# A change to a kernel

A Trainium2 kernel in Tile for eight cores. Each change is traced through the code before it is run; then its result is given, and at the end why.

## The inputs

From the reference program:

~~~python
kernel_name = 'mk_seq_postln_d1_jaxref_r8_77414c'
~~~

The reference program's inputs, by name, type and shape, before any split over the cores:

~~~text
L0_attn_x: bfloat16 [2, 1024, 128]
L0_attn_wq: bfloat16 [128, 128]
L0_attn_bq: bfloat16 [128]
L0_attn_wk: bfloat16 [128, 128]
L0_attn_bk: bfloat16 [128]
L0_attn_wv: bfloat16 [128, 128]
L0_attn_bv: bfloat16 [128]
L0_attn_wo: bfloat16 [128, 128]
L0_attn_bo: bfloat16 [128]
L0_ffn_w1_w: bfloat16 [512, 128]
L0_ffn_w1_s: bfloat16 [512]
L0_ffn_w2_w: bfloat16 [512, 128]
L0_ffn_w2_s: bfloat16 [512]
L0_ffn_h1_w: bfloat16 [512, 512]
L0_ffn_h1_s: bfloat16 [512]
L0_ffn_h2_w: bfloat16 [512, 512]
L0_ffn_h2_s: bfloat16 [512]
L0_ffn_w3_w: bfloat16 [128, 512]
L0_ffn_w3_s: bfloat16 [128]
~~~

## The kernel

This version passes the check below.

~~~python
import math
from concourse import bass, mybir
from concourse.libnrt import PhysicalAddress, get_dma_mask_from_physical, logical_to_physical_core_id
BF = mybir.dt.bfloat16
F32 = mybir.dt.float32
I32 = mybir.dt.int32
ALU = mybir.AluOpType
ACT = mybir.ActivationFunctionType
ET = mybir.EngineType
def input_shard_spec():
    return {"L0_attn_x": ("core_a", None, None)}
def kernel(tc, ins, outs):
    nc = tc.nc
    out = outs[0]
    x = ins["L0_attn_x"]
    nc.scalar.preload_act_table_set("exp_and_others")
    with (
        tc.sbuf_pool(name="w", bufs=1) as wp,
        tc.sbuf_pool(name="pp", bufs=6) as ppool,
        tc.psum_pool(name="misc", bufs=1) as psm,
    ):
        xn = wp.tile([128, 8, 128], BF, name="xn")
        wqkvo = wp.tile([128, 4, 128], BF, name="wqkvo")
        bcol = wp.tile([128, 4], BF, name="bcol")
        bo = wp.tile([1, 128], BF, name="bo")
        wn = {n: wp.tile([128, 4, ci], BF, name="n_" + n) for n, ci in (("w1", 128), ("w2", 128), ("h1", 512), ("h2", 512))}
        wn["w3"] = wp.tile([128, 1, 512], BF, name="n_w3")
        scl = wp.tile([128, 5, 4], BF, name="scl")
        def ld_attn_w(eng, i, n):
            eng.dma_start(out=wqkvo[:, i, :], in_=ins["L0_attn_" + n][:, :])
        def ld_ffn(eng, n):
            eng.dma_start(out=wn[n][:], in_=ins[f"L0_ffn_{n}_w"][:, :].rearrange("(p c) i -> p c i", c=wn[n].shape[1]))
        def ld_scl(eng, i, n):
            if n == "w3":
                eng.dma_start(out=scl[:, 4, 0:1], in_=ins["L0_ffn_w3_s"][:].unsqueeze(1))
            else:
                eng.dma_start(out=scl[:, i, :], in_=ins[f"L0_ffn_{n}_s"][:].rearrange("(p c) -> p c", c=4))
        def ld_b(eng, i, n):
            eng.dma_start(out=bcol[:, i : i + 1], in_=ins["L0_attn_" + n][:].unsqueeze(1))
        xv = x[0].rearrange("(p c) d -> p c d", c=8)
        for hf in range(2):
            nc.sync.dma_start(out=xn[:, 4 * hf : 4 * hf + 4, :], in_=xv[:, 4 * hf : 4 * hf + 4, :])
        ld_attn_w(nc.sync, 0, "wq")
        ld_attn_w(nc.sync, 1, "wk")
        ld_b(nc.sync, 0, "bq")
        ld_b(nc.sync, 1, "bk")
        ld_attn_w(nc.sync, 2, "wv")
        ld_attn_w(nc.sync, 3, "wo")
        ld_ffn(nc.sync, "h1")
        ld_scl(nc.sync, 2, "h1")
        ld_ffn(nc.sync, "w1")
        ld_scl(nc.sync, 0, "w1")
        ld_ffn(nc.sync, "w2")
        ld_scl(nc.sync, 1, "w2")
        ld_ffn(nc.sync, "h2")
        ld_scl(nc.sync, 3, "h2")
        ld_ffn(nc.sync, "w3")
        ld_scl(nc.sync, 4, "w3")
        ld_b(nc.sync, 2, "bv")
        nc.sync.dma_start(out=bo[:], in_=ins["L0_attn_bo"][:].unsqueeze(0))
        ident = wp.tile([128, 128], BF, name="ident")
        nc.gpsimd.memset(ident[:], 1.0)
        nc.gpsimd.affine_select(out=ident[:], in_=ident[:], compare_op=ALU.is_equal, fill=0.0, base=0, pattern=[[-1, 128]], channel_multiplier=1)
        mask = wp.tile([128, 16], F32, name="mask")
        nc.gpsimd.memset(mask[:], 0.25)
        nc.gpsimd.affine_select(out=mask[:], in_=mask[:], compare_op=ALU.is_ge, fill=0.0, base=0, pattern=[[-8, 16]], channel_multiplier=1)
        nc.gpsimd.affine_select(out=mask[:], in_=mask[:], compare_op=ALU.is_ge, fill=0.0, base=7, pattern=[[8, 16]], channel_multiplier=-1)
        ones = wp.tile([1, 128], BF, name="ones")
        nc.gpsimd.memset(ones[:], 1.0)
        xT = wp.tile([128, 8, 128], BF, name="xT")
        wT = wp.tile([128, 4, 128], BF, name="wT")
        kT = wp.tile([128, 8, 128], BF, name="kT")
        qs = wp.tile([128, 2, 128], BF, name="qs")
        qm = wp.tile([128, 2, 16, 128], BF, name="qm")
        v1 = wp.tile([128, 8, 16, 9], BF, name="v1")
        xqT = wp.tile([128, 2, 128], BF, name="xqT")
        bvb = wp.tile([128, 128], BF, name="bvb")
        zt = wp.tile([128, 512], BF, name="zt")
        nc.vector.memset(zt[:], 0.0)
        nc.vector.memset(v1[:, :, :, 8], 1.0)
        nc.vector.memset(bvb[:], 1.0)
        ws = {n: wp.tile(list(wn[n].shape), BF, name="s_" + n) for n in wn}
        wt = {n: wp.tile([128, nb, 128], BF, name="t_" + n) for n, nb in (("w1", 4), ("w2", 4), ("h1", 16), ("h2", 16), ("w3", 4))}
        si = {"w1": 0, "w2": 1, "h1": 2, "h2": 3, "w3": 4}
        def scale_w(eng, n, c):
            if n == "w2":
                eng.tensor_scalar(ws[n][:, c, :], wn[n][:, c, :], scl[:, si[n], c : c + 1], 0.5, ALU.mult, ALU.mult)
            else:
                eng.tensor_scalar(ws[n][:, c, :], wn[n][:, c, :], scl[:, si[n], c : c + 1], None, ALU.mult)
        sched = tc.manual_schedule(engines={ET.PE, ET.Activation, ET.DVE})
        with sched:
            pid = nc.tensor.partition_id()
            qoff = nc.tensor.snap((pid % 4) * 32)
            def warm(ps, n):
                for _ in range(n):
                    nc.tensor.matmul(ps, lhsT=zt[:, 0:128], rhs=zt[:], start=True, stop=True)
            with tc.psum_pool(name="ps0", bufs=1, reuse_waits="tile") as ps0:
                vps = [ps0.tile([128, 4, 128], F32, name="vps1")]
                xps = [ps0.tile([128, 4, 128], BF, name=f"xps{i}") for i in range(2)]
                qps = ps0.tile([128, 256], F32, name="qps")
                kps = [ps0.tile([128, 4, 128], F32, name=f"kps{i}") for i in range(2)]
                vps.insert(0, ps0.tile([128, 4, 128], F32, name="vps0"))
                wps = psm.tile([128, 4, 128], BF, name="m")
                warm(vps[1][:].rearrange("p c d -> p (c d)"), 6)
                for c in range(4):
                    nc.tensor.transpose(xps[0][:, c, :], xn[:, c, :], ident[:])
                nc.vector.tensor_copy(xT[:, 0:4, :], xps[0][:])
                for c in range(4):
                    nc.tensor.transpose(xps[1][:, c, :], xn[:, 4 + c, :], ident[:])
                nc.scalar.copy(xT[:, 4:8, :], xps[1][:])
                for i in range(2):
                    nc.tensor.transpose(wps[:, i, :], wqkvo[:, i, :], ident[:])
                nc.vector.tensor_copy(wT[:, 0:2, :], wps[:, 0:2, :])
                dyn = xT[:, :, bass.ds(qoff, 32)].rearrange("d c p -> d p c")
                nc.tensor.matmul(qps[:], lhsT=wT[:, 0, :], rhs=dyn, start=True, stop=True)
                nc.tensor.matmul(kps[0][:], lhsT=wT[:, 1, :], rhs=xT[:, 0:4, :], start=True, stop=True)
                nc.tensor.matmul(kps[1][:], lhsT=wT[:, 1, :], rhs=xT[:, 4:8, :], start=True, stop=True)
                def mk_qm(b, h):
                    nc.vector.tensor_scalar(qm[:, b, h, :], qs[:, b, :], mask[:, h : h + 1], None, ALU.mult)
                nc.vector.tensor_scalar(qs[:, 0, :], qps[:, 0:128], bcol[:, 0:1], None, ALU.add)
                nc.scalar.activation(kT[:, 0:2, :], kps[0][:, 0:2, :], ACT.Identity, bias=bcol[:, 1:2])
                for h in range(4, 8):
                    nc.scalar.mul(qm[:, 0, h, :], qs[:, 0, :], mask[:, h : h + 1])
                for h in (0, 1, 2, 3, 8, 9, 10, 11, 12, 13, 14, 15):
                    mk_qm(0, h)
                nc.tensor.transpose(wps[:, 2, :], wqkvo[:, 2, :], ident[:])
                nc.vector.tensor_scalar(kT[:, 2:4, :], kps[0][:, 2:4, :], bcol[:, 1:2], None, ALU.add)
                nc.vector.tensor_copy(wT[:, 2, :], wps[:, 2, :])
                nc.vector.tensor_scalar(kT[:, 4:8, :], kps[1][:], bcol[:, 1:2], None, ALU.add)
                nc.vector.tensor_scalar(qs[:, 1, :], qps[:, 128:256], bcol[:, 0:1], None, ALU.add)
                def v_proj(hf):
                    for c in range(4):
                        nc.tensor.matmul(vps[hf][:, c, :], lhsT=xT[:, 4 * hf + c, :], rhs=wT[:, 2, :], start=True, stop=True)
                    nc.vector.tensor_copy(
                        v1[:, 4 * hf : 4 * hf + 4, :, 0:8], vps[hf][:].rearrange("p c (h e) -> p c h e", e=8)
                    )
                v_proj(0)
                v_proj(1)
            for n in ("w1", "w2", "w3"):
                for c in range(wn[n].shape[1]):
                    scale_w(nc.gpsimd, n, c)
            attn = wp.tile([128, 2, 128], BF, name="attn")
            attnT = wp.tile([128, 2, 128], BF, name="attnT")
            x1 = wp.tile([128, 2, 128], BF, name="x1")
            x1T = wp.tile([128, 2, 128], BF, name="x1T")
            h0 = wp.tile([128, 2, 4, 128], BF, name="h0")
            h1 = wp.tile([128, 2, 4, 128], BF, name="h1")
            h2 = wp.tile([128, 2, 4, 128], BF, name="h2")
            y_out = [wp.tile([128, 128], BF, name=f"y{b}") for b in range(2)]
            def normalise(b, av):
                rec = wp.tile([128, 16], F32, name=f"rec{b}")
                nc.vector.reciprocal(rec[:], av[:, b, :, 8])
                nc.vector.tensor_tensor(
                    attn[:, b, :].rearrange("p (h e) -> p h e", e=8),
                    av[:, b, :, 0:8],
                    rec[:].unsqueeze(2).to_broadcast([128, 16, 8]),
                    ALU.mult,
                )
            def transp(src, dst, ps):
                nc.tensor.transpose(ps[:, 0:128], src, ident[:])
                nc.vector.tensor_copy(dst, ps[:, 0:128])
            def oproj(b, ps):
                r = ps[:, 0:128]
                nc.tensor.matmul(r, lhsT=xqT[:, b, :], rhs=ident[:], start=True, stop=False)
                nc.tensor.matmul(r, lhsT=ones[:], rhs=bo[:], start=False, stop=False)
                nc.tensor.matmul(r, lhsT=bvb[:], rhs=wT[:, 3, :], start=False, stop=False)
            def oproj2(b, ps):
                nc.tensor.matmul(ps[:, 0:128], lhsT=attnT[:, b, :], rhs=wT[:, 3, :], start=False, stop=True)
            def layernorm(src, dst, tag):
                st = wp.tile([128, 6], F32, name="st" + tag)
                mv = wp.tile([128, 2], F32, name="mv" + tag)
                nc.vector.bn_stats(st[:], src)
                nc.vector.bn_aggr(mv[:], st[:])
                v = wp.tile([128, 1], F32, name="ve" + tag)
                y = wp.tile([128, 1], F32, name="y" + tag)
                t = wp.tile([128, 1], F32, name="t" + tag)
                nc.vector.tensor_scalar(v[:], mv[:, 1:2], 1e-5, -0.5, ALU.add, ALU.mult)
                nc.vector.tensor_scalar(y[:].bitcast(I32), v[:].bitcast(I32), 1, None, ALU.logical_shift_right)
                nc.vector.tensor_scalar(
                    y[:].bitcast(I32), y[:].bitcast(I32), -1.0, float(0x5F3759DF + 0x40000000 - 0x00400000), ALU.mult, ALU.add
                )
                for _ in range(2):
                    nc.vector.scalar_tensor_tensor(t[:], y[:], v[:], y[:], ALU.mult, ALU.mult)
                    nc.vector.scalar_tensor_tensor(y[:], t[:], 1.5, y[:], ALU.add, ALU.mult)
                nc.vector.tensor_scalar(dst, src, mv[:, 0:1], y[:], ALU.subtract, ALU.mult)
            def ffn_in(b, hf, pa, pb):
                for c in range(2):
                    nc.tensor.matmul(pa[:, c, :], lhsT=wt["w1"][:, 2 * hf + c, :], rhs=x1T[:, b, :], start=True, stop=True)
                for c in range(2):
                    nc.tensor.matmul(pb[:, c, :], lhsT=wt["w2"][:, 2 * hf + c, :], rhs=x1T[:, b, :], start=True, stop=True)
            def ffn_glu(b, hf, pa, pb):
                th = wp.tile([128, 2, 128], BF, name=f"th{b}{hf}")
                u = wp.tile([128, 2, 128], BF, name=f"u{b}{hf}")
                g = wp.tile([128, 2, 128], BF, name=f"g{b}{hf}")
                nc.scalar.activation(th[:], pa, ACT.Tanh, scale=0.5)
                nc.vector.tensor_copy(g[:], pb)
                nc.vector.tensor_tensor(u[:], pa, g[:], ALU.mult)
                nc.vector.scalar_tensor_tensor(h0[:, b, 2 * hf : 2 * hf + 2, :], th[:], 1.0, u[:], ALU.add, ALU.mult)
            def ffn_mm(b, n, src, ps, cs=range(4)):
                for c in cs:
                    for i in range(4):
                        nc.tensor.matmul(ps[:, c, :], lhsT=wt[n][:, c * 4 + i, :], rhs=src[:, b, i, :], start=(i == 0), stop=(i == 3))
            def ffn_out(b, ps):
                r = ps[:, 0:128]
                nc.tensor.matmul(r, lhsT=x1T[:, b, :], rhs=ident[:], start=True, stop=False)
                for i in range(4):
                    nc.tensor.matmul(r, lhsT=h2[:, b, i, :], rhs=wt["w3"][:, i, :], start=False, stop=(i == 3))
            jobs = []
            for n, no, ni in (("h1", 4, 4), ("w1", 4, 1), ("w2", 4, 1), ("h2", 4, 4), ("w3", 1, 4)):
                jobs += [(n, o, i) for o in range(no) for i in range(ni)]
            def w_transposes(js):
                ps = psm.tile([128, 4, 128], BF, name="m")
                n, o, i = js[0]
                for s, (n_, o_, i_) in enumerate(js):
                    src = ws[n_][:, o_, :] if ws[n_].shape[2] == 128 else ws[n_][:, o_, i_::4]
                    nc.tensor.transpose(ps[:, s, :], src, ident[:])
                at = o if n in ("w1", "w2") else o * 4 + i
                nc.vector.tensor_copy(wt[n][:, at : at + len(js), :], ps[:, 0 : len(js), :])
            with tc.psum_pool(name="psa", bufs=1, reuse_waits="tile") as psa, tc.psum_pool(name="pss", bufs=3, reuse_waits="tile") as pss:
                av = psa.tile([128, 2, 16, 9], F32, name="av")
                s_of, p_of = {}, {}
                def unit(u):
                    b, r = u // 16, u % 16
                    if u < 4:
                        return 0, u % 2, u // 2
                    return b, r // 2, r % 2
                def scores(u):
                    b, kb, hp = unit(u)
                    s = pss.tile([128, 8, 128], F32, name="s")
                    for j in range(2):
                        h = 8 * hp + 4 * j
                        nc.tensor.matmul(s[:, 4 * j : 4 * j + 4, :], lhsT=kT[:, kb, :], rhs=qm[:, b, h : h + 4, :], start=True, stop=True)
                    s_of[u] = s
                def expo(u):
                    p = ppool.tile([128, 8, 128], BF, name="p")
                    nc.scalar.activation(p[:], s_of.pop(u)[:], ACT.Exp)
                    p_of[u] = p
                def avmm(u):
                    b, kb, hp = unit(u)
                    p = p_of.pop(u)
                    for j in range(8):
                        h = 8 * hp + j
                        nc.tensor.matmul(
                            av[:, b, h, :], lhsT=p[:, j, :], rhs=v1[:, kb, h, :],
                            start=(kb == 0 and h == 0), stop=(kb == 7), skip_group_check=True,
                        )
                m = {}
                dve = [("qm", h) for h in range(16)]
                for i, n in ((2, "h1"), (9, "h2")):
                    for c in range(4):
                        dve.insert(i + 2 * c, (n, c))
                for u in range(3):
                    scores(u)
                for u in range(32):
                    expo(u)
                    if u + 3 < 32:
                        scores(u + 3)
                    for v in {0: (), 1: (), 2: (0,), 3: (1, 2), 4: (3, 4)}.get(u, (u,)):
                        avmm(v)
                    if u == 1:
                        ps = psm.tile([128, 4, 128], BF, name="m")
                        nc.tensor.transpose(ps[:, 0, :], wqkvo[:, 3, :], ident[:])
                        nc.vector.tensor_copy(wT[:, 3, :], ps[:, 0, :])
                        nc.vector.tensor_scalar(bvb[:], bvb[:], bcol[:, 2:3], None, ALU.mult)
                    elif u == 2:
                        ps = psm.tile([128, 512], F32, name="m")
                        nc.tensor.matmul(ps[:, 0:256], lhsT=ident[:], rhs=dyn, start=True, stop=True)
                        nc.vector.tensor_copy(xqT[:].rearrange("p b q -> p (b q)"), ps[:, 0:256])
                    if u >= 2:
                        for n, c in dve[:2]:
                            if n == "qm":
                                mk_qm(1, c)
                            else:
                                scale_w(nc.vector, n, c)
                        dve = dve[2:]
                    if u >= 5 and jobs and u != 16:
                        w_transposes(jobs[:4])
                        jobs = jobs[4:]
                    if u == 16:
                        normalise(0, av)
                    elif u == 17:
                        transp(attn[:, 0, :], attnT[:, 0, :], psm.tile([128, 1024], BF, name="m"))
                    elif u == 18:
                        m["r1"] = psm.tile([128, 512], F32, name="m")
                        oproj(0, m["r1"])
                        oproj2(0, m["r1"])
                        layernorm(m["r1"][:, 0:128], x1[:, 0, :], "a0")
                    elif u == 22:
                        transp(x1[:, 0, :], x1T[:, 0, :], psm.tile([128, 1024], BF, name="m"))
                    elif u in (23, 26):
                        m["ab"] = psm.tile([128, 4, 128], F32, name="m")
                        ffn_in(0, (u - 23) // 3, m["ab"][:, 0:2, :], m["ab"][:, 2:4, :])
                    if u in (24, 27):
                        ffn_glu(0, (u - 24) // 3, m["ab"][:, 0:2, :], m["ab"][:, 2:4, :])
                    elif u == 29:
                        m["h1"] = psm.tile([128, 4, 128], F32, name="m")
                        ffn_mm(0, "h1", h0, m["h1"], range(0, 2))
                    elif u == 30:
                        ffn_mm(0, "h1", h0, m["h1"], range(2, 4))
                normalise(1, av)
            with tc.psum_pool(name="pt", bufs=1, reuse_waits="tile") as pt:
                dm = pt.tile([128, 512], F32, name="dm")
                nc.scalar.activation(h1[:, 0], m["h1"][:], ACT.Gelu)
                r1 = pt.tile([128, 512], F32, name="r1")
                oproj(1, r1)
                warm(dm[:], 2)
                tps = pt.tile([128, 1024], BF, name="tps")
                transp(attn[:, 1, :], attnT[:, 1, :], tps)
                warm(dm[:], 1)
                oproj2(1, r1)
                layernorm(r1[:, 0:128], x1[:, 1, :], "a1")
                warm(dm[:], 3)
                q2 = psm.tile([128, 4, 128], F32, name="m")
                ffn_mm(0, "h2", h1, q2)
                nc.scalar.activation(h2[:, 0], q2[:], ACT.Gelu)
                warm(dm[:], 2)
                tps2 = pt.tile([128, 1024], BF, name="tps")
                transp(x1[:, 1, :], x1T[:, 1, :], tps2)
                warm(dm[:], 1)
                ab = [pt.tile([128, 4, 128], F32, name=f"ab{hf}") for hf in range(2)]
                for hf in range(2):
                    ffn_in(1, hf, ab[hf][:, 0:2, :], ab[hf][:, 2:4, :])
                for hf in range(2):
                    ffn_glu(1, hf, ab[hf][:, 0:2, :], ab[hf][:, 2:4, :])
                r2 = [pt.tile([128, 512], F32, name=f"r2{b}") for b in range(2)]
                ffn_out(0, r2[0])
                warm(dm[:], 2)
                layernorm(r2[0][:, 0:128], y_out[0][:], "b0")
                for n, src, dst in (("h1", h0, h1), ("h2", h1, h2)):
                    ps = [pt.tile([128, 4, 128], F32, name=f"ab{hf}") for hf in range(2)]
                    for hf in range(2):
                        for i2 in range(2):
                            for c in range(2):
                                for i in (2 * i2, 2 * i2 + 1):
                                    nc.tensor.matmul(
                                        ps[hf][:, c, :], lhsT=wt[n][:, (2 * hf + c) * 4 + i, :], rhs=src[:, 1, i, :],
                                        start=(c == 0 and i == 0), stop=(i == 3), skip_group_check=True,
                                    )
                        nc.scalar.activation(dst[:, 1, 2 * hf : 2 * hf + 2, :], ps[hf][:, 0:2, :], ACT.Gelu)
                ffn_out(1, r2[1])
                layernorm(r2[1][:, 0:128], y_out[1][:], "b1")
        ov = out.rearrange("t s e -> (t s) e").rearrange("(r b m) e -> b r m e", m=128, b=2)
        gat = [nc.dram_tensor(f"gat{b}", [8, 128, 128], BF) for b in range(2)]
        with tc.collective(replica_groups=[list(range(8))], shared_outs=[g[:, :, :] for g in gat], sems=2) as cc:
            for b in range(2):
                for arm in tc.SwitchCoreId([ET.Pool, ET.SP]):
                    rank = arm.logical % 8
                    to = logical_to_physical_core_id(arm.logical - rank, arm.node_id_4, trn_type="TRN2")
                    pa = PhysicalAddress.from_phys(to, node_id=arm.node_id_4)
                    cc.remote_dma(
                        gat[b][rank, :, :], y_out[b][:], remote_sem=cc.sems[b], pid=pa.pnc, routing_id=pa.rid,
                        dma_engine_mask=get_dma_mask_from_physical(arm.pa.phys, to),
                    )
                    if rank == 0:
                        inc = 0
                        for r in range(8):
                            ps = logical_to_physical_core_id(arm.logical + r, arm.node_id_4, trn_type="TRN2")
                            inc += get_dma_mask_from_physical(ps, to).bit_count()
                        cc.wait_inc(cc.sems[b], inc, acquire=[gat[b][:, :, :]])
                        nc.sync.dma_start(out=ov[b], in_=gat[b][:, :, :])
~~~

## The check

Each version is built for the chip and then run in the instruction-level simulator with its race detector on. The run must end, and the outputs must be finite and agree with the reference within bounds. A version can fail by a data race, a semaphore race, a deadlock, NaN or inf, wrong values, a read of memory that it has not written, or a refusal by the build. The simulator fills memory that was never written with NaN and refuses most reads of bytes that still belong to an earlier tile. Tile gives a tile its slot at its first write; tiles of one tag take their slots in the order in which the code first writes them, while other ready work may be reordered; a deadlock over slots is found when the kernel is built.

## Change 1, to the kernel above

~~~diff
--- before.py
+++ after.py
@@ -46,12 +46,12 @@
         ld_b(nc.sync, 1, "bk")
         ld_attn_w(nc.sync, 2, "wv")
         ld_attn_w(nc.sync, 3, "wo")
-        ld_ffn(nc.sync, "h1")
-        ld_scl(nc.sync, 2, "h1")
         ld_ffn(nc.sync, "w1")
         ld_scl(nc.sync, 0, "w1")
         ld_ffn(nc.sync, "w2")
         ld_scl(nc.sync, 1, "w2")
+        ld_ffn(nc.sync, "h1")
+        ld_scl(nc.sync, 2, "h1")
         ld_ffn(nc.sync, "h2")
         ld_scl(nc.sync, 3, "h2")
         ld_ffn(nc.sync, "w3")
@@ -93,15 +93,16 @@
             qoff = nc.tensor.snap((pid % 4) * 32)
             def warm(ps, n):
                 for _ in range(n):
-                    nc.tensor.matmul(ps, lhsT=zt[:, 0:128], rhs=zt[:], start=True, stop=True)
+                    nc.tensor.matmul(ps, lhsT=zt[:, 0:128], rhs=zt[:, 0 : ps.shape[1]], start=True, stop=True)
+            def mk_qm(b, h):
+                nc.vector.tensor_scalar(qm[:, b, h, :], qs[:, b, :], mask[:, h : h + 1], None, ALU.mult)
             with tc.psum_pool(name="ps0", bufs=1, reuse_waits="tile") as ps0:
-                vps = [ps0.tile([128, 4, 128], F32, name="vps1")]
+                wps = ps0.tile([128, 4, 128], BF, name="wps")
                 xps = [ps0.tile([128, 4, 128], BF, name=f"xps{i}") for i in range(2)]
+                kps = [ps0.tile([128, 4, 128], F32, name="kps0")]
                 qps = ps0.tile([128, 256], F32, name="qps")
-                kps = [ps0.tile([128, 4, 128], F32, name=f"kps{i}") for i in range(2)]
-                vps.insert(0, ps0.tile([128, 4, 128], F32, name="vps0"))
-                wps = psm.tile([128, 4, 128], BF, name="m")
-                warm(vps[1][:].rearrange("p c d -> p (c d)"), 6)
+                kps.append(ps0.tile([128, 4, 128], F32, name="kps1"))
+                warm(kps[1][:].rearrange("p c d -> p (c d)"), 2)
                 for c in range(4):
                     nc.tensor.transpose(xps[0][:, c, :], xn[:, c, :], ident[:])
                 nc.vector.tensor_copy(xT[:, 0:4, :], xps[0][:])
@@ -112,30 +113,25 @@
                     nc.tensor.transpose(wps[:, i, :], wqkvo[:, i, :], ident[:])
                 nc.vector.tensor_copy(wT[:, 0:2, :], wps[:, 0:2, :])
                 dyn = xT[:, :, bass.ds(qoff, 32)].rearrange("d c p -> d p c")
+                nc.tensor.matmul(kps[0][:], lhsT=wT[:, 1, :], rhs=xT[:, 0:4, :], start=True, stop=True)
                 nc.tensor.matmul(qps[:], lhsT=wT[:, 0, :], rhs=dyn, start=True, stop=True)
-                nc.tensor.matmul(kps[0][:], lhsT=wT[:, 1, :], rhs=xT[:, 0:4, :], start=True, stop=True)
-                nc.tensor.matmul(kps[1][:], lhsT=wT[:, 1, :], rhs=xT[:, 4:8, :], start=True, stop=True)
-                def mk_qm(b, h):
-                    nc.vector.tensor_scalar(qm[:, b, h, :], qs[:, b, :], mask[:, h : h + 1], None, ALU.mult)
                 nc.vector.tensor_scalar(qs[:, 0, :], qps[:, 0:128], bcol[:, 0:1], None, ALU.add)
                 nc.scalar.activation(kT[:, 0:2, :], kps[0][:, 0:2, :], ACT.Identity, bias=bcol[:, 1:2])
-                for h in range(4, 8):
-                    nc.scalar.mul(qm[:, 0, h, :], qs[:, 0, :], mask[:, h : h + 1])
-                for h in (0, 1, 2, 3, 8, 9, 10, 11, 12, 13, 14, 15):
+                nc.scalar.activation(kT[:, 2:4, :], kps[0][:, 2:4, :], ACT.Identity, bias=bcol[:, 1:2])
+                nc.tensor.matmul(kps[1][:], lhsT=wT[:, 1, :], rhs=xT[:, 4:8, :], start=True, stop=True)
+                for h in range(8):
                     mk_qm(0, h)
                 nc.tensor.transpose(wps[:, 2, :], wqkvo[:, 2, :], ident[:])
-                nc.vector.tensor_scalar(kT[:, 2:4, :], kps[0][:, 2:4, :], bcol[:, 1:2], None, ALU.add)
                 nc.vector.tensor_copy(wT[:, 2, :], wps[:, 2, :])
+                nc.vector.tensor_scalar(qs[:, 1, :], qps[:, 128:256], bcol[:, 0:1], None, ALU.add)
                 nc.vector.tensor_scalar(kT[:, 4:8, :], kps[1][:], bcol[:, 1:2], None, ALU.add)
-                nc.vector.tensor_scalar(qs[:, 1, :], qps[:, 128:256], bcol[:, 0:1], None, ALU.add)
-                def v_proj(hf):
-                    for c in range(4):
-                        nc.tensor.matmul(vps[hf][:, c, :], lhsT=xT[:, 4 * hf + c, :], rhs=wT[:, 2, :], start=True, stop=True)
-                    nc.vector.tensor_copy(
-                        v1[:, 4 * hf : 4 * hf + 4, :, 0:8], vps[hf][:].rearrange("p c (h e) -> p c h e", e=8)
-                    )
-                v_proj(0)
-                v_proj(1)
+                for h in range(8, 16):
+                    mk_qm(0, h)
+            def v_proj(hf):
+                vps = psm.tile([128, 4, 128], F32, name="m")
+                for c in range(4):
+                    nc.tensor.matmul(vps[:, c, :], lhsT=xT[:, 4 * hf + c, :], rhs=wT[:, 2, :], start=True, stop=True)
+                nc.vector.tensor_copy(v1[:, 4 * hf : 4 * hf + 4, :, 0:8], vps[:].rearrange("p c (h e) -> p c h e", e=8))
             for n in ("w1", "w2", "w3"):
                 for c in range(wn[n].shape[1]):
                     scale_w(nc.gpsimd, n, c)
@@ -171,17 +167,8 @@
                 mv = wp.tile([128, 2], F32, name="mv" + tag)
                 nc.vector.bn_stats(st[:], src)
                 nc.vector.bn_aggr(mv[:], st[:])
-                v = wp.tile([128, 1], F32, name="ve" + tag)
                 y = wp.tile([128, 1], F32, name="y" + tag)
-                t = wp.tile([128, 1], F32, name="t" + tag)
-                nc.vector.tensor_scalar(v[:], mv[:, 1:2], 1e-5, -0.5, ALU.add, ALU.mult)
-                nc.vector.tensor_scalar(y[:].bitcast(I32), v[:].bitcast(I32), 1, None, ALU.logical_shift_right)
-                nc.vector.tensor_scalar(
-                    y[:].bitcast(I32), y[:].bitcast(I32), -1.0, float(0x5F3759DF + 0x40000000 - 0x00400000), ALU.mult, ALU.add
-                )
-                for _ in range(2):
-                    nc.vector.scalar_tensor_tensor(t[:], y[:], v[:], y[:], ALU.mult, ALU.mult)
-                    nc.vector.scalar_tensor_tensor(y[:], t[:], 1.5, y[:], ALU.add, ALU.mult)
+                nc.gpsimd.tensor_scalar(y[:], mv[:, 1:2], 1e-5, -0.5, ALU.add, ALU.pow)
                 nc.vector.tensor_scalar(dst, src, mv[:, 0:1], y[:], ALU.subtract, ALU.mult)
             def ffn_in(b, hf, pa, pb):
                 for c in range(2):
@@ -191,11 +178,11 @@
             def ffn_glu(b, hf, pa, pb):
                 th = wp.tile([128, 2, 128], BF, name=f"th{b}{hf}")
                 u = wp.tile([128, 2, 128], BF, name=f"u{b}{hf}")
-                g = wp.tile([128, 2, 128], BF, name=f"g{b}{hf}")
                 nc.scalar.activation(th[:], pa, ACT.Tanh, scale=0.5)
-                nc.vector.tensor_copy(g[:], pb)
-                nc.vector.tensor_tensor(u[:], pa, g[:], ALU.mult)
-                nc.vector.scalar_tensor_tensor(h0[:, b, 2 * hf : 2 * hf + 2, :], th[:], 1.0, u[:], ALU.add, ALU.mult)
+                nc.vector.scalar_tensor_tensor(u[:], th[:], 1.0, pa, ALU.add, ALU.mult)
+                return th, u
+            def ffn_glu2(b, hf, pb, u):
+                nc.vector.tensor_tensor(h0[:, b, 2 * hf : 2 * hf + 2, :], pb, u[:], ALU.mult)
             def ffn_mm(b, n, src, ps, cs=range(4)):
                 for c in cs:
                     for i in range(4):
@@ -206,23 +193,28 @@
                 for i in range(4):
                     nc.tensor.matmul(r, lhsT=h2[:, b, i, :], rhs=wt["w3"][:, i, :], start=False, stop=(i == 3))
             jobs = []
-            for n, no, ni in (("h1", 4, 4), ("w1", 4, 1), ("w2", 4, 1), ("h2", 4, 4), ("w3", 1, 4)):
+            for n, no, ni in (("w1", 4, 1), ("w2", 4, 1), ("h1", 4, 4), ("h2", 4, 4), ("w3", 1, 4)):
                 jobs += [(n, o, i) for o in range(no) for i in range(ni)]
+            flat = {n: 0 for n in wt}
             def w_transposes(js):
                 ps = psm.tile([128, 4, 128], BF, name="m")
-                n, o, i = js[0]
                 for s, (n_, o_, i_) in enumerate(js):
                     src = ws[n_][:, o_, :] if ws[n_].shape[2] == 128 else ws[n_][:, o_, i_::4]
                     nc.tensor.transpose(ps[:, s, :], src, ident[:])
-                at = o if n in ("w1", "w2") else o * 4 + i
-                nc.vector.tensor_copy(wt[n][:, at : at + len(js), :], ps[:, 0 : len(js), :])
+                at = 0
+                while at < len(js):
+                    n = js[at][0]
+                    k = sum(1 for j in js[at:] if j[0] == n)
+                    nc.vector.tensor_copy(wt[n][:, flat[n] : flat[n] + k, :], ps[:, at : at + k, :])
+                    flat[n] += k
+                    at += k
             with tc.psum_pool(name="psa", bufs=1, reuse_waits="tile") as psa, tc.psum_pool(name="pss", bufs=3, reuse_waits="tile") as pss:
                 av = psa.tile([128, 2, 16, 9], F32, name="av")
                 s_of, p_of = {}, {}
                 def unit(u):
                     b, r = u // 16, u % 16
-                    if u < 4:
-                        return 0, u % 2, u // 2
+                    if u < 8:
+                        return 0, u % 4, u // 4
                     return b, r // 2, r % 2
                 def scores(u):
                     b, kb, hp = unit(u)
@@ -233,7 +225,12 @@
                     s_of[u] = s
                 def expo(u):
                     p = ppool.tile([128, 8, 128], BF, name="p")
-                    nc.scalar.activation(p[:], s_of.pop(u)[:], ACT.Exp)
+                    s = s_of.pop(u)
+                    if u == 0:
+                        for j in range(2):
+                            nc.scalar.activation(p[:, 4 * j : 4 * j + 4, :], s[:, 4 * j : 4 * j + 4, :], ACT.Exp)
+                    else:
+                        nc.scalar.activation(p[:], s[:], ACT.Exp)
                     p_of[u] = p
                 def avmm(u):
                     b, kb, hp = unit(u)
@@ -246,23 +243,27 @@
                         )
                 m = {}
                 dve = [("qm", h) for h in range(16)]
-                for i, n in ((2, "h1"), (9, "h2")):
+                for i, n in ((8, "h1"), (17, "h2")):
                     for c in range(4):
                         dve.insert(i + 2 * c, (n, c))
                 for u in range(3):
                     scores(u)
+                    if u == 1:
+                        v_proj(0)
                 for u in range(32):
                     expo(u)
                     if u + 3 < 32:
                         scores(u + 3)
-                    for v in {0: (), 1: (), 2: (0,), 3: (1, 2), 4: (3, 4)}.get(u, (u,)):
+                    if u == 0:
+                        v_proj(1)
+                    for v in {0: (), 1: (), 2: (), 3: (0,), 4: (1, 2), 5: (3, 4), 6: (5, 6)}.get(u, (u,)):
                         avmm(v)
-                    if u == 1:
+                    if u == 2:
                         ps = psm.tile([128, 4, 128], BF, name="m")
                         nc.tensor.transpose(ps[:, 0, :], wqkvo[:, 3, :], ident[:])
                         nc.vector.tensor_copy(wT[:, 3, :], ps[:, 0, :])
                         nc.vector.tensor_scalar(bvb[:], bvb[:], bcol[:, 2:3], None, ALU.mult)
-                    elif u == 2:
+                    elif u == 3:
                         ps = psm.tile([128, 512], F32, name="m")
                         nc.tensor.matmul(ps[:, 0:256], lhsT=ident[:], rhs=dyn, start=True, stop=True)
                         nc.vector.tensor_copy(xqT[:].rearrange("p b q -> p (b q)"), ps[:, 0:256])
@@ -273,9 +274,10 @@
                             else:
                                 scale_w(nc.vector, n, c)
                         dve = dve[2:]
-                    if u >= 5 and jobs and u != 16:
-                        w_transposes(jobs[:4])
-                        jobs = jobs[4:]
+                    if jobs and (5 <= u < 16 or u in (17, 19, 20, 21, 25, 28)):
+                        k = 3 if u < 16 else 2
+                        w_transposes(jobs[:k])
+                        jobs = jobs[k:]
                     if u == 16:
                         normalise(0, av)
                     elif u == 17:
@@ -291,40 +293,43 @@
                         m["ab"] = psm.tile([128, 4, 128], F32, name="m")
                         ffn_in(0, (u - 23) // 3, m["ab"][:, 0:2, :], m["ab"][:, 2:4, :])
                     if u in (24, 27):
-                        ffn_glu(0, (u - 24) // 3, m["ab"][:, 0:2, :], m["ab"][:, 2:4, :])
+                        hf = (u - 24) // 3
+                        _, uu = ffn_glu(0, hf, m["ab"][:, 0:2, :], m["ab"][:, 2:4, :])
+                        ffn_glu2(0, hf, m["ab"][:, 2:4, :], uu)
                     elif u == 29:
                         m["h1"] = psm.tile([128, 4, 128], F32, name="m")
                         ffn_mm(0, "h1", h0, m["h1"], range(0, 2))
                     elif u == 30:
                         ffn_mm(0, "h1", h0, m["h1"], range(2, 4))
+                assert not jobs and not dve
                 normalise(1, av)
             with tc.psum_pool(name="pt", bufs=1, reuse_waits="tile") as pt:
-                dm = pt.tile([128, 512], F32, name="dm")
+                dm = pt.tile([128, 128], F32, name="dm")
                 nc.scalar.activation(h1[:, 0], m["h1"][:], ACT.Gelu)
                 r1 = pt.tile([128, 512], F32, name="r1")
                 oproj(1, r1)
-                warm(dm[:], 2)
+                warm(dm[:], 3)
                 tps = pt.tile([128, 1024], BF, name="tps")
                 transp(attn[:, 1, :], attnT[:, 1, :], tps)
-                warm(dm[:], 1)
+                warm(dm[:], 4)
                 oproj2(1, r1)
                 layernorm(r1[:, 0:128], x1[:, 1, :], "a1")
-                warm(dm[:], 3)
+                warm(dm[:], 8)
                 q2 = psm.tile([128, 4, 128], F32, name="m")
                 ffn_mm(0, "h2", h1, q2)
                 nc.scalar.activation(h2[:, 0], q2[:], ACT.Gelu)
-                warm(dm[:], 2)
                 tps2 = pt.tile([128, 1024], BF, name="tps")
                 transp(x1[:, 1, :], x1T[:, 1, :], tps2)
-                warm(dm[:], 1)
+                warm(dm[:], 4)
                 ab = [pt.tile([128, 4, 128], F32, name=f"ab{hf}") for hf in range(2)]
+                r2 = [pt.tile([128, 512], F32, name=f"r2{b}") for b in range(2)]
                 for hf in range(2):
                     ffn_in(1, hf, ab[hf][:, 0:2, :], ab[hf][:, 2:4, :])
+                uu = [ffn_glu(1, hf, ab[hf][:, 0:2, :], ab[hf][:, 2:4, :])[1] for hf in range(2)]
                 for hf in range(2):
-                    ffn_glu(1, hf, ab[hf][:, 0:2, :], ab[hf][:, 2:4, :])
-                r2 = [pt.tile([128, 512], F32, name=f"r2{b}") for b in range(2)]
+                    ffn_glu2(1, hf, ab[hf][:, 2:4, :], uu[hf])
                 ffn_out(0, r2[0])
-                warm(dm[:], 2)
+                warm(dm[:], 12)
                 layernorm(r2[0][:, 0:128], y_out[0][:], "b0")
                 for n, src, dst in (("h1", h0, h1), ("h2", h1, h2)):
                     ps = [pt.tile([128, 4, 128], F32, name=f"ab{hf}") for hf in range(2)]
~~~

### Trace

1. Hunks in order.
 - DMA order: the `h1` loads move after `w2` on the sync queue.
 - `warm` slices `zt` by `ps.shape[1]`, and `mk_qm` moves up.
 - `ps0` tiles become `wps`, `xps0/1`, `kps0`, `qps`, `kps1`; `wps` leaves tag `m`.
 - The projection order changes, and heads 4–7 of `qm` move from ACT to DVE.
 - `v_proj` becomes a tile of tag `m`, called inside the unit loop.
 - `layernorm` replaces the bit-trick chain by one `nc.gpsimd.tensor_scalar(... ALU.add, ALU.pow)`.
 - GLU is split in two and `g` is dropped.
 - `jobs` are reordered, taken 3 or 2 at a time, with a `flat` cursor.
 - `unit` uses a new order for u<8, `expo(0)` is split, and the `dve` insert points and avmm lag change.
 - Tail: `dm` is 128 wide, warm counts change, and `r2` tiles are named earlier.

2. PSUM room. `ps0` holds six one-bank tiles plus `m`, 7 of 8 banks. `psa` has `av` = 2·16·9·4 = 1152 B, one bank; `pss` has 3 × 4096 B, six banks; with `m`, 8. `pt` has `dm`, `r1`, `tps`, `ab0`, `ab1`, `r20`, `r21` = 7, plus `m` = 8. `dm` shrinks to 512 B but still takes a padded bank. All fit.

3. `warm` shapes. `kps[1][:].rearrange("p c d -> p (c d)")` is [128,512], so the rhs is `zt[:, 0:512]`. `dm[:]` gives `zt[:, 0:128]`, N=128 into 128 columns. `zt` is memset whole before. Each warm matmul has `start=True`, and the later `kps[1]` matmul starts with `start=True` as well, so nothing is summed onto the warm result.

4. Projection order. `kps[0]` needs `wT[:,1]` and `xT[:,0:4]`, both copied earlier. ACT reads `kps[0][:,0:2]` and then `[:,2:4]`, together filling kT 0–3; DVE fills kT 4–7 from `kps[1]`. Is any `qm[:,0]` head missing now that ACT's `mul` is gone? `range(8)` and then `range(8, 16)` cover 16 heads, after `qs[:,0]`. Both halves of `qs` are written from `qps`. `wps[:,2]` is transposed before its copy to `wT[:,2]`.

5. Unit map. For u=0..7: kb = u%4, hp = u//4, giving kb 0–3 in both head halves. u=8 gives r=8: kb 4, hp 0; u=15 gives kb 7, hp 1. Batch 0 has 16 distinct pairs. u=16 gives (1,0,0) and u=31 gives (1,7,1). Coverage is complete.

6. `av` accumulation. Does the new order break `start=(kb == 0 and h == 0)`? The lag table runs 0 at u=3, 1 and 2 at u=4, 3 and 4 at u=5, 5 and 6 at u=6, 7 at u=7, so unit 0 goes first. Its h=0 matmul clears the bank's bits; heads 1–7 then find clear bits and overwrite. Unit 4 (kb 0, hp 1) writes heads 8–15 for the first time, also onto clear bits. The Trainium skill's PSUM page says a matmul without `first_mm` overwrites where the bit is clear and adds where it is set, and the columns are disjoint. Unit 16 clears again once batch 0's sums are finished; data stays for `normalise(0, av)`.

7. `p` slots. At u=3, p0–p3 are live; at u=4, p1–p4; never more than 4 of 6. `s` has three slots, and `scores(u+3)` follows `expo(u)`, which frees one. `expo(0)` writes `p[:,0:4]` and `p[:,4:8]`, all 8 heads, from both banks of `s`.

8. `v_proj` on tag `m`. PE order is scores 0, scores 1, v_proj(0), scores 2, scores 3, v_proj(1), with avmm(0) at u=3. v_proj(1) waits for the DVE copy of the first tile, which sits behind `qm` 8–15 and the kT 4–7 add. Could that be a cycle? Those DVE operations need only `qps`, `kps[1]` and `wps`, produced before the scores on PE; scores(3) needs only exp(0) and kT. No edge runs back. `v1` chunks 0–3 precede avmm(0); chunks 4–7 precede unit 8. Column 8 was memset earlier.

9. `dve` list. Inserting at 8,10,12,14 and then 17,19,21,23 gives 24 entries, two per u from u=2, so it empties at u=13. Indices 0–7 are qm 0–7 (u=2..5); h1 chunks 0–3 land at u=6,7,8,9; h2 chunks at u=10,11,12,13; qm15 (index 22) at u=13. scores(16), issued at u=13 before that trip's `dve`, uses heads 0–7: written by u=5. scores(17), at u=14, uses heads 8–15: written by u=13.

10. `jobs` total 4+4+16+16+4 = 44. u=5..15 take 33; u=17,19,20,21,25 take 10 (43); u=28 takes the last. Both assertions hold. h1 job index 8 at u=7 reads chunk 0, scaled at u=6; index 12 at u=9 reads chunk 1 (u=7); index 20 at u=11 reads chunk 3 (u=9). h2 index 24 at u=13 reads chunk 0 (u=10); chunk 3, index 36, comes at u=19. w1, w2 and w3 are scaled on GpSimd earlier in the code.

11. `flat`. At u=6 the group is w1(3), w2(0), w2(1): k=1 to `wt["w1"][3]`, then k=2 to `wt["w2"][0:2]`. At u=21 the group is h2(3,3), w3(0,0): h2 slot 15, w3 slot 0. The cursor equals o·4+i because the jobs are sequential. w1 and w2 finish by u=7, before u=23; h1 by u=12, before u=29; h2 by u=21; w3 by u=28, before `ffn_out`.

12. Tag `m` lifetimes. `r1` is allocated and consumed at u=18. `ab` lives over 23–24 and 26–27; the extra groups fall at 25 and 28, outside. `m["h1"]` starts at 29 and is read by Gelu before `q2` is written. No transposes fall between a tile's first write and last read.

13. GLU. u = (tanh(a/2)+1)·a, h0 = pb·u, with 0.5 in w2: the same product. Each DVE instruction has one PSUM input (`pa` with `th`, `pb` with `u`), respecting the PSUM page's limit of one. In the tail both `ffn_glu2` reads of `ab` precede the second pair of `ab` tiles.

14. `layernorm`. The GpSimd operands `y` and `mv` are both SBUF fp32, so the no-PSUM rule is met. DVE → GpSimd → DVE is a tile dependency, and Tile supplies the waits. (var+1e-5)^-0.5 is positive and finite, the same quantity as before. The Trainium skill does not say whether GpSimd takes `pow`; this remains the least supported operand. Names `ya0`, `yb0` do not collide with `y0`, `y1`.

15. Could Pool stall? The remaining Pool work ahead of the pow is scaling and setup, fed by loads alone. The batch-0 collective needs `y_out[0]`, which does not depend on the `b1` pow, so either Pool order ends.

16. Weighing. No printed line yields a fault. The riskiest new access is `v1` in avmm(0), closed by `v_proj(0)` being issued between scores(1) and scores(2) with a tracked copy; the GpSimd `pow` leaves a small risk of a refusal. The forecast is that it passes.

Verdict before the run: it passes the check (chance of passing: 87 in 100).

### Result

The version was refused by the build.

~~~text
AssertionError: tensor_scalar on nc.gpsimd: op0=add and op1=pow must each be one of bypass, add, subtract, mult, max, min, is_equal, is_gt, is_ge, is_le, is_lt, the Pool engine's TENSOR_SCALAR op set (neuron-cc: NCC_IXCG966 "Instruction engine check failed (Pool)"; a bit-vector op pair is a Vector-engine-only form there, NCC_IBIR766). not_equal and the bit-vector ops run on nc.vector.tensor_scalar; divide, pow, mod and abs_max on neither engine's tensor_scalar
~~~

## Trying a fix

The message refuses a `tensor_scalar` on `nc.gpsimd` with op0=add and op1=pow. The only such line is the one the change adds in `layernorm`: `nc.gpsimd.tensor_scalar(y[:], mv[:, 1:2], 1e-5, -0.5, ALU.add, ALU.pow)`. Step 14 noted the doubt about `pow` but forecast a pass. The message also bars `pow` from `nc.vector.tensor_scalar`, so changing the engine alone cannot help. The other Pool `tensor_scalar` calls come from `scale_w` and use only `mult`, which is in the listed set. A repair has to supply (var + 1e-5)^-0.5 from accepted operations. The chain that the change removed does so: a shift for the seed, then two Newton steps. The shift is a bit-vector operation, which the message places on the Vector engine, so the chain goes back there inside `layernorm`, serving all four calls.

~~~diff
--- before.py
+++ after.py
@@ -169,5 +169,14 @@
                 nc.vector.bn_aggr(mv[:], st[:])
                 y = wp.tile([128, 1], F32, name="y" + tag)
-                nc.gpsimd.tensor_scalar(y[:], mv[:, 1:2], 1e-5, -0.5, ALU.add, ALU.pow)
+                v = wp.tile([128, 1], F32, name="ve" + tag)
+                t = wp.tile([128, 1], F32, name="t" + tag)
+                nc.vector.tensor_scalar(v[:], mv[:, 1:2], 1e-5, -0.5, ALU.add, ALU.mult)
+                nc.vector.tensor_scalar(y[:].bitcast(I32), v[:].bitcast(I32), 1, None, ALU.logical_shift_right)
+                nc.vector.tensor_scalar(
+                    y[:].bitcast(I32), y[:].bitcast(I32), -1.0, float(0x5F3759DF + 0x40000000 - 0x00400000), ALU.mult, ALU.add
+                )
+                for _ in range(2):
+                    nc.vector.scalar_tensor_tensor(t[:], y[:], v[:], y[:], ALU.mult, ALU.mult)
+                    nc.vector.scalar_tensor_tensor(y[:], t[:], 1.5, y[:], ALU.add, ALU.mult)
                 nc.vector.tensor_scalar(dst, src, mv[:, 0:1], y[:], ALU.subtract, ALU.mult)
             def ffn_in(b, hf, pa, pb):
~~~

No `pow` remains, and the restored chain is the one that passed in the kernel before the change. It adds two small SBUF tiles per call and no PSUM, and it removes the Pool round trip. The refusal came at build time, so a slot deadlock or a race from the new `v_proj` and `ps0` order could still have been hidden. Steps 8 to 12, recounted, show no backward edge, late operand or overlapping `m` tile, which favours a pass. Chance of passing: 90 in 100.

The patched version passed the check.

The run confirms that the patch cures the fault: the build accepts the version and the check passes, though it was not run on a chip. It gives up one part of the change, the move of this step to Pool. "Step 14 noted the doubt about `pow` but forecast a pass" is wrong on one point: step 16 holds the forecast. No other printed `tensor_scalar` needs mending.

## Why change 1 failed

The rule that decides the case is that both ops of a `tensor_scalar` must be ones that the issuing engine's form accepts; an SBUF operand of a fitting dtype and a correct wait do not make an op legal. The rule comes from the message, a build assertion that cites neuron-cc. Before the change the ALU ops named in `layernorm` were only multiply, add, subtract and a shift, all issued on `nc.vector`, so this assertion had nothing to refuse there. The first trace of `layernorm`, the call tagged "a0" at u == 18, is likely where the build stops.

On a chip. The build refuses this version, so no program exists and nothing reaches a chip.

The trace in hindsight. Step 14 stood at the faulty line and went past it. It checked memory space, dtype and dependency order, and left the op itself as "the least supported operand". That Pool takes this op pair was assumed without support, and step 16 gave it only "a small risk of a refusal".

The printed code held a warning: the removed chain spent a shift, a multiply-add on the int32 view and two Newton rounds on the Vector engine and used no pow, and no other `tensor_scalar` printed uses `ALU.pow`. That does not prove the rule, but it marks the op as new and unsupported by the passing version. The exact list of ops is printed only in the message.

A smaller slip: step 12 says that Gelu reads `m["h1"]` before `q2` is written, which holds, but its list leaves out the `v_proj` tiles and the u == 2, 3, 17 and 22 tiles of tag `m`; none changes the result. Step 11 says that the cursor equals o·4+i, which is true of h1, h2 and w3 only: for w1 and w2, with one job per o, it equals o, the index that `ffn_in` reads. Step 8 says that scores(3) needs only exp(0) and kT, but it also reads heads 0–7 of `qm`, which the Vector engine writes earlier, so its conclusion of no cycle stands. Step 16's "No printed line yields a fault" is false, since the `pow` line is the fault. The patch replaces that line alone, so the pass agrees with the conclusions on order, room and lifetimes.

To carry over. When a change moves arithmetic to another engine or brings in a new ALU op, check each of op0 and op1 against that engine's set for that very instruction; `pow` is refused in a `tensor_scalar` on Pool and on the Vector engine alike, so changing the engine alone does not make it legal.
